# A change to a kernel

A Trainium2 kernel in raw Bass. Each change is traced through the code before it is run; then its result is given, and at the end why.

## The inputs

The reference program's inputs, by name, type and shape:

~~~text
x: float32 [512, 1024]
src: int32 [8192]
dst: int32 [8192]
L0_gnn_W_hh: float32 [2048, 1024]
L0_gnn_b_hh: float32 [1024]
L0_gnn_W_oo: float32 [2048, 1024]
L0_gnn_b_oo: float32 [1024]
L0_gnn_W_ho: float32 [2048, 1024]
L0_gnn_b_ho: float32 [1024]
L0_gnn_W_a: float32 [1024, 1]
L0_gnn_b_a: float32 [1]
L0_gnn_W_hn: float32 [2048, 1024]
L0_gnn_b_hn: float32 [1024]
L0_gnn_W_on: float32 [2048, 1024]
L0_gnn_b_on: float32 [1024]
L1_gnn_W: float32 [1024, 1024]
L1_gnn_b: float32 [1024]
~~~

## The kernel

This version passes the check below. Parts that the changes do not touch are left out, as marked.

~~~python
from contextlib import ExitStack
import concourse.bass as bass
from concourse import mybir
P = 128
FB = 512
ALU = mybir.AluOpType
ACT = mybir.ActivationFunctionType
AX = mybir.AxisListType
F32 = mybir.dt.float32
F32R = mybir.dt.float32r
U16 = mybir.dt.uint16
BF16 = mybir.dt.bfloat16
# ... lines 13 to 15 left out
E_HH, E_OO = 256, 1280
NH = 128
EPS = 1e-5
TINY = 1e-30
BIG = 1e30
def gnn_kernel(nc, x, src, dst, W_hh, b_hh, W_oo, b_oo, W_ho, b_ho, W_a, b_a,
               W_hn, b_hn, W_on, b_on, W1t, b1, out):
    N, D = x.shape
    E = src.shape[0]
    NM = N // P
    KT = D // P
    NN = D // FB
    ET = E // P
    T_HH, T_OO = E_HH // P, E_OO // P
    T_HO = ET - T_HH - T_OO
    EARLY = T_HH + T_OO
    assert NM == 4 and KT == 8 and NN == 2 and N == FB and NH == P
    with ExitStack() as ctx:
        def sem(name):
            return ctx.enter_context(nc.semaphore(name))
        BASE = 16512
        assert BASE >= nc.sbuf_base
        at = {}
        def sb(name, shape, dt, size=None, over=None, shift=0):
            width = mybir.dt.size(dt)
            for n in shape[1:]:
                width *= n
            if over is None:
                off = at.get("end", BASE)
                at["end"] = off + -(-(size or width) // 32) * 32
            else:
                off = at[over] + shift
            at[name] = off
            return nc.alloc_sbuf_tensor_at(name, shape, dt, offset=off)
        actT_h = sb("actT_h", [P, KT, N], F32R)
        actT_l = sb("actT_l", [P, KT, N], F32R)
        hrow = sb("hrow", [P, NM, D], F32)
        ring_h = sb("ring_h", [P, KT, FB], F32R)
        ring_l = sb("ring_l", [P, KT, FB], F32R)
        RAW = 8
        raw = sb("raw", [P, RAW, FB], F32)
        GB = 8
        gath = sb("gath", [P, GB, D], F32)
        logit_d = sb("logit_d", [P, 3, NM, N], F32)
        count_d = sb("count_d", [P, 3, NM, N], U16)
        OS = 4
        G, TC = 8, 7
# ... lines 63 to 76 left out
        code = sb("code", [ET, 1], F32)
        GROUPS = {g: -(-ET // g) for g in (G, TC)}
        pow8 = sb("pow8", [1, G, G + 3], F32)
# ... lines 80 to 85 stand in the diff
        tabl_i = sb("tabl_i", [P, ET, 2], U32)
        hh_i = sb("hh_i", [P, 2 * T_HH], I32)
        lgh = sb("lgh", [P, T_HH, NN], F32)
# ... lines 89 to 98 left out
        nmx = sb("nmx", [P, NM], F32)
        den3 = sb("den3", [P, NM, 3], F32)
        den = sb("den", [P, NM], F32)
# ... lines 102 to 107 stand in the diff
        rs_t = sb("rs_t", [P, NM], F32)
# ... lines 109 to 116 stand in the diff
        attT_l = sb("attT_l", [P, NM, N], F32R, over="logit_d", shift=8 * NM * N)
        mask_b = [sb("mask_ho", [P, NM, N], BF16, over="bias2"),
                  sb("mask_oo", [P, NM, N], BF16, over="bias2", shift=4 * D),
# ... lines 120 to 123 left out
        ps = ctx.enter_context(nc.psum_tensor("ps", [P, 8, FB], F32))
        tab_a = nc.dram_tensor("tab_a", [2 * N, D], F32).ap()
        tab_b = nc.dram_tensor("tab_b", [2 * N, D], F32).ap()
        h_d = nc.dram_tensor("h_d", [N, D], F32).ap()
# ... lines 128 to 132 left out
        s_raw = [sem(f"raw_loaded{i}") for i in range(RAW)]
        s_high = sem("w_high_ready")
        s_low = sem("w_low_ready")
        s_slot = sem("w_slots_free")
        s_bank = sem("table_banks_done")
        s_copied = sem("table_banks_free")
# ... lines 139 to 143 left out
        s_gconst = sem("consts_made")
        s_v = sem("vector_chain")
        s_rsin = sem("rsqrt_input")
        s_root = sem("square_roots")
        s_h = sem("h_rows")
        s_hd = sem("h_stored")
        s_hrow = sem("h_reloaded")
# ... lines 151 to 160 stand in the diff
        s_tl = sem("transposed_low")
        s_idxT = sem("edges_transposed")
        s_spanok = sem("edge_blocks_ready")
        s_idxok = sem("edges_ready")
        s_ga = [sem(f"gathered_src{i}") for i in range(GB)]
        s_g = [sem(f"gathered{i}") for i in range(GB)]
        s_cdone = sem("counts_ready")
        s_ccopy = sem("counts_copied")
        s_edge = sem("gather_slots_free")
# ... lines 170 to 175 stand in the diff
        s_exp = sem("exp_done")
        s_rden = sem("row_sums_ready")
        s_att = sem("attention_ready")
# ... lines 179 to 191 left out
        def passes(hi, lo, mh, ml):
            return ((hi, mh), (hi, ml), (lo, mh))
        block = ctx.enter_context(nc.Block())
# ... lines 195 to 204 stand in the diff
        TP_H = KT
        TP_ATT = TP_H + NM
        TP_Z = TP_ATT + KT
        def chunk_done(eng, q):
            eng.wait_ge(s_slot, KT + q * KT + KT)
        @block.sync
        def _(sp):
# ... lines 212 to 219 stand in the diff
            load_chunk(W_ho, 0, 0, 0)
            for m in range(NM):
                sp.wait_ge(s_h, m + 1)
                sp.dma_start(h_d[m * P:(m + 1) * P, :], hrow[:, m, :]).then_inc(s_hd, 16)
# ... lines 224 to 226 left out
            for n in range(NN):
                for half in range(2):
                    load_chunk(W_hh, half * D, n, CH_HH + 2 * n + half)
# ... lines 230 to 243 stand in the diff
                    i = n * NM + m
                    sp.wait_ge(s_out, i + 1)
                    sp.dma_start(out[m * P:(m + 1) * P, n * FB:(n + 1) * FB], topsum[:, m, n * FB:(n + 1) * FB]).then_inc(s_outst[i], 16)
            for i in range(2 * NM):
                sp.wait_ge(s_outst[i], 16)
        @block.gpsimd
        def _(pool):
            nc.gpsimd.iota(iota_f[:, :], [[1, N]], base=0, channel_multiplier=0,
                           allow_small_or_imprecise_dtypes=True).then_inc(s_gconst, 1)
# ... lines 253 to 255 left out
            nc.gpsimd.affine_select(out=ident[:, :], in_=ident[:, :], compare_op=ALU.not_equal, fill=1.0,
                                    base=0, pattern=[[-1, P]], channel_multiplier=1).then_inc(s_gconst, 1)
            pool.wait_ge(s_gconst, 3)
            nc.gpsimd.tensor_copy(ident_b[:, :], ident[:, :]).then_inc(s_gconst, 1)
            nc.gpsimd.iota(rowid[:, :], [[P, NM]], base=0, channel_multiplier=1,
                           allow_small_or_imprecise_dtypes=True).then_inc(s_gconst, 1)
            for j in range(G):
# ... lines 263 to 268 stand in the diff
            pool.dma_start(ba[:, :], b_a.rearrange("(a d) -> a d", a=1).partition_broadcast(P)).then_inc(s_const, 16)
            def bias(place, b):
                pool.dma_start(bias2[:, place, :], b.rearrange("(a d) -> a d", a=1).partition_broadcast(P)).then_inc(s_bias, 16)
# ... lines 272 to 274 left out
            pool.wait_ge(s_hd, 16 * NM)
# ... lines 276 to 292 left out
            def gather_add(q, kinds):
                c = USE[q, 0]
                pool.wait_ge(s_ga[c % GB], c // GB * 16 + 16)
                pool.indirect_dma_start(out=gath[:, c % GB, :], out_offset=None, in_=tab_b[0:kinds * N, :],
                                        in_offset=bass.IndirectOffsetOnAxis(ap=tabl_i[:, q, 1:2], axis=0),
                                        compute_op=ALU.add).then_inc(s_g[c % GB], 16)
# ... lines 299 to 301 left out
            def kinds_of(q):
                return 1 if q < T_HO else 2
            LAG = 2
# ... lines 305 to 311 stand in the diff
            pool.wait_ge(s_copied, NM + NM * 4)
            for q in range(FIRST):
                if q in PLAIN:
                    gather_dst(q, 1)
                else:
                    gather_add(q, 1)
            bias(0, b_hh)
            for q in range(FIRST, TG):
                if q == T_HO:
                    tables_landed(2)
                gather_src(q, kinds_of(q))
                if q in PLAIN:
                    gather_dst(q, kinds_of(q))
                if q - LAG >= FIRST and q - LAG not in PLAIN:
                    gather_add(q - LAG, kinds_of(q - LAG))
            for q in range(TG - LAG, TG):
                if q not in PLAIN:
                    gather_add(q, 2)
            pool.wait_ge(s_ohu, OS + 2 * ET)
            for i in range(4):
                pool.wait_ge(s_st[i], 16 * (len(TABLES) + 2))
# ... lines 333 to 341 left out
        def bank_done(eng, q, m):
            if m < NM - 1:
                eng.wait_ge(s_bank, TABLES.index(q) * (NM - 1) + m + 1)
            else:
                chunk_done(eng, q)
        FIRST_COUNTS, LOOP_COUNTS = 1, 3
        COUNT_AT = {(4, 0): (48,), (4, 1): (49,), (4, 2): (50,), (4, 3): (51,), (4, 6): (52, 53), (4, 7): (54, 55),
                    (5, 2): (56, 57), (5, 3): (58, 59), (5, 4): (60, 61), (5, 7): (62, 63)}
# ... lines 350 to 381 stand in the diff
        def _(act):
            for j, e in enumerate((src, dst)):
                rows = e.rearrange("(t p) -> t p", p=P)
                to = 0
                for first, n in ((EARLY, T_HO), (T_HH, T_OO), (0, T_HH)):
                    act.dma_start(rows_i[to:to + n, j, :], rows[first:first + n, :]).then_inc(s_idx, 16)
# ... lines 388 to 395 left out
            for m in range(NM):
                act.wait_ge(s_norm, m + 1)
                nc.scalar.activation(hrow[:, m, :], hrow[:, m, :], ACT.Relu).then_inc(s_h, 1)
            def high(dst, b, count):
                act.wait_ge(s_tp, count)
                nc.scalar.copy(dst, ps[:, b, :]).then_inc(s_th, 1)
# ... lines 402 to 409 stand in the diff
                nc.scalar.copy(count_d[:, t, :, :], ps[:, 0:NM, :]).then_inc(s_ccopy, 1)
            def table(q, m):
                n, r = q % NN, (N if q >= CH_OO else 0) + m * P
# ... lines 413 to 426 left out
            def copy_top(c):
                chunk_done(act, CH_EDGE + c)
                for m in NODE[0][c][3]:
# ... lines 430 to 433 left out
                    nc.scalar.copy(stage[:, i % 4, :], ps[:, NM + m, :]).then_inc(s_copied, 1)
                    act.wait_ge(s_copied, NM + len(TABLES) * NM + i + 1)
                    act.dma_start(top_d[m * P:(m + 1) * P, n * FB:(n + 1) * FB], stage[:, i % 4, :]).then_inc(s_st[i % 4], 16)
            def logit_parts(q):
                act.wait_ge(s_oh, ET + ORDER[q] + 1)
                s = SLOT[q]
                for i in (1, 2, 0):
                    ins = nc.scalar.mul(onehot[:, s, 1 + i, :], onehot[:, s, 1, :], lgs[:, i, q:q + 1])
# ... lines 442 to 468 stand in the diff
            for q in range(CH_EDGE + 4):
                edge_chunk(q)
            for p in LAST_SUMS:
                logit_parts(p)
            q = CH_EDGE + 4
            act.wait_ge(s_edge, TG + GB)
            act.wait_ge(s_hrow, 16 * NM)
# ... lines 476 to 478 left out
            for k in range(NM):
                for t in range(3):
                    nc.scalar.activation(logit_d[:, t, k, :], logit_d[:, t, k, :], ACT.Exp,
                                         bias=nmx[:, k:k + 1]).then_inc(s_exp, 1)
            for k in range(NM):
                act.wait_ge(s_rden, k + 1)
                nc.scalar.mul(logit_d[:, 0, k, :], logit_d[:, 0, k, :], rden[:, k:k + 1]).then_inc(s_att, 1)
                if k == 0:
                    copy_top(3)
            for k in range(NM):
                high(attT_h[:, k, :], k, TP_H + k + 1)
# ... lines 490 to 499 stand in the diff
            q += 4
            rounds(q * KT, (q + 1) * KT)
            root(2)
            for m in range(NM):
                act.wait_ge(s_norm, NM + m + 1)
                nc.scalar.activation(hrow_h[:, m, :], topsum[:, m, :], ACT.Relu).then_inc(s_hr_h, 1)
            for k in range(KT):
                high(actT_h[:, k, :], k, TP_Z + k + 1)
            rounds((q + 1) * KT, (q + 2) * KT)
        @block.tensor
# ... lines 510 to 516 stand in the diff
                    skip_runtime_bounds_check_because="the codes are packed on the chip, 3 bits each")[1][0]
            def accumulate(code, t, s, parts):
                lo = code >> (3 * t)
                def block(j):
                    for i in range(parts):
                        mm = nc.tensor.matmul(ps[:, bass.ds((lo + j) & 3, 1), :].rearrange("p a n -> p (a n)"),
# ... lines 523 to 532 left out
            def open_masked(t, made):
                pe.wait_ge(s_mask, made)
                for b in range(NM):
                    nc.tensor.matmul(ps[:, b, :], ident_b[:, :], mask_b[t][:, b, :], start=True, stop=False, skip_group_check=True)
            def close_banks(done):
                for b in range(NM):
                    mm = nc.tensor.matmul(ps[:, b, :], zeros_r[:, 0:P], zeros_r[:, :], start=False, stop=True, skip_group_check=True)
                mm.then_inc(done, 1)
            pe.wait_ge(s_h, NM)
            for k in range(KT):
                for m in range(NM):
                    mm = nc.tensor.transpose(ps[:, k, m * P:(m + 1) * P], hrow[:, m, k * P:(k + 1) * P], ident[:, :])
                mm.then_inc(s_tp, 1)
            pe.wait_ge(s_tl, TP_H)
            pe.wait_ge(s_idxT, 1)
            for j in range(3):
                nc.tensor.transpose(ps[:, 0, j * ET:(j + 1) * ET], rows_f[:, j, :], ident[0:ET, 0:ET])
            nc.tensor.transpose(ps[0:1, 1, 0:ET], code[:, :], ident[0:ET, 0:ET]).then_inc(s_idxT, 1)
            def product(b, pairs):
# ... lines 552 to 562 stand in the diff
                        for i, (w, v) in enumerate(passes(actT_h[:, k, m * P:(m + 1) * P], actT_l[:, k, m * P:(m + 1) * P],
                                                          ring_h[:, k, :], ring_l[:, k, :])):
                            mm = nc.tensor.matmul(ps[:, first + m, :], w, v, start=(k == 0 and i == 0),
                                                  stop=(k == KT - 1 and i == 2))
                        if counted and k == KT - 1 and m < NM - 1:
                            mm.then_inc(s_bank, 1)
# ... lines 569 to 576 stand in the diff
                    reg[0] = codes(g0 + k // 4, G)
                for j in range(2):
                    t = 2 * k + j
                    pe.wait_ge(s_oh, g0 * G + t + 1)
                    accumulate(reg[0], t % G, t % OS, 1)
# ... lines 582 to 593 left out
            def hh_transposes(k):
                if k in (5, 7):
                    if k == 5:
                        pe.wait_ge(s_spanok, 1)
                        for i in range(2 * T_HH):
                            pe.wait_ge(s_hg[i], 16)
# ... lines 600 to 606 stand in the diff
                                mm = nc.tensor.transpose(ps[:, b, c:c + P], gath[:, NM + 2 * t + f // KT, f % KT * P:(f % KT + 1) * P], ident[:, :])
                        mm.then_inc(s_ftp, 1)
# ... lines 609 to 663 stand in the diff
            for c, (_, _, _, ms) in enumerate(NODE[0]):
                free = None
                if waits[c]:
                    free = lambda m: pe.wait_ge(s_copied, waits[c] + (m if c == 0 else 0))
                chunk(q + c, NM, ms, free, before=lambda k: sums(SUMS_AT.get((q + c, k), ())))
            sums(LAST_SUMS)
            pe.wait_ge(s_kfree, 3 * NM)
            q += 4
            for m in range(NM):
                pe.wait_ge(s_att, m + 1)
                for k in range(NM):
                    mm = nc.tensor.transpose(ps[:, k, m * P:(m + 1) * P], logit_d[:, 0, m, k * P:(k + 1) * P], ident[:, :])
# ... lines 676 to 679 left out
            for f in range(KT):
                if f == 1:
                    pe.wait_ge(s_copied, base + 8)
                if f == 3:
                    pe.wait_ge(s_adj, 1)
                    for m in range(NM):
                        for k in range(NM):
                            mm = nc.tensor.matmul(ps[:, 6, m:m + 1], adj[:, k, m * P:(m + 1) * P], ones[:, :], start=(k == 0), stop=(k == NM - 1))
                    mm.then_inc(s_deg, 1)
                if f == 6:
                    pe.wait_ge(s_dinv, 1)
                    for m in range(NM):
                        for k in range(NM):
                            mm = nc.tensor.matmul(ps[:, 7, m:m + 1], adj[:, k, m * P:(m + 1) * P], dinv[:, k:k + 1], start=(k == 0), stop=(k == NM - 1))
# ... lines 694 to 699 left out
            pe.wait_ge(s_tl, TP_Z)
            for c, (_, _, n, ms) in enumerate(NODE[1][:3]):
                chunk(q + c, n * NM, ms)
# ... lines 703 to 709 stand in the diff
                    if m == NM - 1:
                        mm.then_inc(s_slot, 1)
                    elif k == KT - 1:
                        mm.then_inc(s_updbank, 1)
# ... lines 714 to 716 left out
            for k in range(NM):
                pe.wait_ge(s_hr_l, NM + k + 1)
                for f in range(NM):
                    c = slice(f * P, (f + 1) * P)
                    for i, (w, v) in enumerate(passes(hrow_h[:, k, c], hrow_l[:, k, c], adj_h[:, k, :], adj_l[:, k, :])):
                        mm = nc.tensor.matmul(ps[:, f, :], w, v, start=(k == 0 and i == 0), stop=(k == NM - 1 and i == 2))
                    if k == NM - 1:
                        mm.then_inc(s_tp, 1)
# ... lines 725 to 728 left out
            pe.wait_ge(s_tl, TP_Z + KT)
            chunk(q, 0, range(NM))
# ... lines 731 to 737 stand in the diff
                mm.then_inc(s_lastbank, 1)
        @block.vector
        def _(dve):
            dve.sem_inc(s_low, RAW)
            dve.sem_inc(s_copied, NM)
            dve.sem_inc(s_edge, GB)
            chain = [0]
            def step(ins):
                chain[0] += 1
                ins.then_inc(s_v, 1)
                dve.wait_ge(s_v, chain[0])
# ... lines 749 to 778 left out
            for m in range(NM):
                norm(m, gath[:, m, :], hrow[:, m, :]).then_inc(s_norm, 1)
            def low(dst, high, b, count):
# ... lines 782 to 788 stand in the diff
            step(nc.vector.tensor_scalar(span_b[:, :], span[:, :], float(P), None, ALU.is_ge))
            for b in range(2, NM):
# ... lines 791 to 794 left out
            nc.vector.scalar_tensor_tensor(out=code[:, :], in0=code[:, :], scalar=4.0, in1=span_b[:, 0:1], op0=ALU.mult, op1=ALU.add)
            nc.vector.tensor_scalar(rows_f[:, 2, :], rows_f[:, 1, :], base[:, 0:1], None, ALU.subtract).then_inc(s_idxT, 1)
# ... lines 797 to 803 stand in the diff
                for m in range(NM):
                    bank_done(dve, q, m)
                    dve.wait_ge(s_st[m], TABLES.index(q) * 16)
                    nc.vector.tensor_tensor(stage[:, m, :], ps[:, NM + m, :], bias2[:, 0 if q < CH_OO else 1, q % NN * FB:(q % NN + 1) * FB],
                                            ALU.add).then_inc(s_copied, 1)
            sums = [0]
            def edge(q):
                c = USE[q, 0]
                if q in PLAIN:
                    d = USE[q, 1]
                    dve.wait_ge(s_ga[c % GB], c // GB * 16 + 16)
                    dve.wait_ge(s_ga[d % GB], d // GB * 16 + 16)
                    nc.vector.tensor_tensor(gath[:, c % GB, :], gath[:, c % GB, :], gath[:, d % GB, :], ALU.add).then_inc(s_sum, 1)
                    sums[0] += 1
                    dve.wait_ge(s_sum, sums[0])
                else:
# ... lines 820 to 829 stand in the diff
                    if t == 0:
                        dve.wait_ge(s_hhc, n + 1)
# ... lines 832 to 850 left out
            def logit_onehots(q):
                dve.wait_ge(s_ohu, SLOT_FREE[q])
                for j, e in ((0, 0), (1, 2)):
# ... lines 854 to 862 stand in the diff
                    dve.wait_ge(s_kind, 1)
                nc.vector.tensor_scalar(mask_b[t][:, :, :], count_d[:, t, :, :], 0.0, -BIG, ALU.is_equal, ALU.mult).then_inc(s_mask, 1)
            def copy_kind(t):
# ... lines 866 to 872 stand in the diff
            dve.wait_ge(s_idxT, 2)
            step(nc.vector.tensor_copy(code_row[:, 0:ET], ps[0:1, 1, 0:ET]))
# ... lines 875 to 880 left out
            nc.vector.tensor_copy(node_f[:, :, :].rearrange("p t j -> p j t"),
                                  ps[:, 0, 0:3 * ET].rearrange("p (j t) -> p j t", j=3)).then_inc(s_spanok, 1)
            dve.wait_ge(s_spanok, 1)
            for a, b, t in ((0, T_HO, 0), (T_HO, TG, 1)):
                step(nc.vector.tensor_scalar(tabl_f[:, a:b, :], node_f[:, a:b, 0:2], float(t * N), None, ALU.add))
# ... lines 886 to 905 stand in the diff
                        hh_edges(q // 2 - 3)
                    if FIRST_COUNTS <= q < FIRST_COUNTS + LOOP_COUNTS:
                        for t in (2 * k, 2 * k + 1):
                            count_onehots((q - FIRST_COUNTS) * 2 * KT + t, t % OS)
                    for t in COUNT_AT.get((q, k), ()):
                        count_onehots(t, t % OS)
                    if (q, k) in INVERSE_AT:
# ... lines 913 to 924 stand in the diff
                        logit_onehots(p)
            for p in LAST_EDGES:
# ... lines 927 to 931 left out
            dve.wait_ge(s_kfree, 3 * NM)
# ... lines 933 to 941 left out
            for k in range(NM):
                for t in range(3):
                    dve.wait_ge(s_exp, 3 * k + t + 1)
                    ins = nc.vector.tensor_tensor_reduce(out=logit_d[:, t, k, :], in0=logit_d[:, t, k, :], in1=count_d[:, t, k, :],
                                                         scale=1.0, scalar=TINY if t == 0 else 0.0, op0=ALU.mult, op1=ALU.add,
# ... lines 947 to 960 left out
            for k in range(NM):
                ins = nc.vector.scalar_tensor_tensor(out=adj[:, k, :], in0=iota_f[:, :], scalar=rowid[:, k:k + 1],
# ... lines 963 to 976 left out
            def update(c):
                _, _, n, ms = NODE[1][c]
# ... lines 979 to 1062 left out
~~~

## The check

Each version is built for the chip and then run in the instruction-level simulator with its race detector on. The run must end, and the outputs must be finite and agree with the reference within bounds. A version can fail by a data race, a semaphore race, a deadlock, NaN or inf, wrong values, a read of memory that it has not written, or a refusal by the build. The simulator fills memory that was never written with NaN and refuses most reads of bytes that still belong to an earlier tile.

## Change 1, to the kernel above

~~~diff
--- before.py
+++ after.py
@@ -80,6 +80,9 @@
         code_row = sb("code_row", [1, ET + G], F32)
         code_w = sb("code_w", [1, ET + G], F32)
         pack_f = sb("pack_f", [1, G + 3], F32)
+        if at["end"] - at["pow8"] < 4 * N // 2:
+            at["end"] = at["pow8"] + 4 * N // 2
+        newton = sb("newton", [P, N // 2], F32, over="pow8")
         pack_i = {g: sb(f"pack{g}_i", [1, GROUPS[g]], I32) for g in (G, TC)}
         node_f = sb("node_f", [P, ET, 3], F32)
         tabl_f = sb("tabl_f", [P, ET, 2], F32, over="logit_d", shift=20 * P)
@@ -102,6 +105,7 @@
         rden = sb("rden", [P, NM], F32)
         rowid = sb("rowid", [P, NM], F32)
         ones = sb("ones", [P, 1], F32)
+        minus = sb("minus", [P, 1], F32)
         var_e = sb("var_e", [P, NM], F32)
         rs_in = sb("rs_in", [P, NM], F32)
         rs_root = sb("rs_root", [P, NM], F32)
@@ -109,8 +113,8 @@
         dinv = sb("dinv", [P, NM], F32)
         wrow = sb("wrow", [P, NM], F32)
         assert at["end"] <= nc.sbuf_usable_end
-        featT_h = sb("featT_h", [P, 2 * KT, E_HH], F32R, over="hrow")
-        featT_l = sb("featT_l", [P, 2 * KT, E_HH], F32R, over="logit_d")
+        actT = sb("actT", [P, KT, N], F32, over="hrow")
+        featT = sb("featT", [P, 2 * KT, E_HH], F32, over="logit_d")
         hrow_h = sb("hrow_h", [P, NM, D], F32R, over="gath")
         hrow_l = sb("hrow_l", [P, NM, D], F32R, over="gath", shift=4 * NM * D)
         attT_h = sb("attT_h", [P, NM, N], F32R, over="logit_d", shift=4 * NM * N)
@@ -151,10 +155,10 @@
         s_hidx = sem("hh_edges_loaded")
         s_hg = [sem(f"hh_rows_gathered{i}") for i in range(2 * T_HH)]
         s_ftp = sem("hh_transposed_banks")
-        s_fth = sem("hh_transposed_high")
-        s_ftl = sem("hh_transposed_low")
+        s_ft = sem("hh_rows_ready")
         s_hhc = sem("hh_banks_done")
         s_hhd = sem("hh_banks_read")
+        s_whole = sem("h_whole")
         s_norm = sem("h_normed")
         s_tp = sem("transposed_banks")
         s_th = sem("transposed_high")
@@ -170,6 +174,7 @@
         s_sum = sem("edge_rows_summed")
         s_oh = sem("onehots_ready")
         s_ohu = sem("onehot_slots_free")
+        s_seed = sem("inverse_seeds")
         s_kind = sem("kind_counted")
         s_kfree = sem("kind_banks_free")
         s_mx = sem("row_max_ready")
@@ -195,10 +200,14 @@
         CH_HH, CH_OO, CH_EDGE = 4, 8, 12
         TABLES = (0, 1, 2, 3, 8, 9, 10, 11)
         TG = T_HO + T_OO
+        def is_split(q):
+            return not CH_HH <= q < CH_EDGE
+        def nth_split(q):
+            return q if q < CH_HH else q - (CH_EDGE - CH_HH)
         hn, on = (W_hn, (0,)), (W_on, (1, 2, 3))
         NODE = [[(w, r, n, ms) for (w, ms), n in order]
                 for r, order in ((0, ((on, 0), (hn, 0), (hn, 1), (on, 1))), (D, ((hn, 0), (hn, 1), (on, 0), (on, 1))))]
-        PLAIN = [q for q in range(T_HO + T_OO) if q % 2]
+        PLAIN = [q for q in range(T_HO + T_OO) if q % 3]
         USES = [(q, e) for q in range(TG) for e in ((0, 1) if q in PLAIN else (0,))]
         USE = {u: c for c, u in enumerate(USES)}
         ADDED = {q: sum(1 for p in range(q + 1) if p not in PLAIN and USE[p, 0] % GB == USE[q, 0] % GB) for q in range(TG)}
@@ -212,8 +221,12 @@
             for m in range(NM):
                 sp.dma_start(gath[:, m, :], x[m * P:(m + 1) * P, :]).then_inc(s_x[m], 16)
             def load(w, row, n, q, k):
-                sp.wait_ge(s_low, q * KT + k + 1)
-                sp.dma_start(raw[:, k % RAW, :], w[bass.ds(row + k * P, P), n * FB:(n + 1) * FB]).then_inc(s_raw[k % RAW], 16)
+                if q:
+                    if is_split(q - 1):
+                        sp.wait_ge(s_low, RAW + nth_split(q - 1) * KT + k + 1)
+                    else:
+                        sp.wait_ge(s_slot, KT + (q - 1) * KT + k + 1)
+                sp.dma_start(raw[:, k % RAW, :], w[row + k * P:row + (k + 1) * P, n * FB:(n + 1) * FB]).then_inc(s_raw[k % RAW], 16)
             def load_chunk(w, row, n, q):
                 for k in range(KT):
                     load(w, row, n, q, k)
@@ -230,14 +243,13 @@
             for half in range(2):
                 for n in range(NN):
                     load_chunk(W_oo, half * D, n, CH_OO + 2 * half + n)
-            chunk_done(sp, CH_HH + 3)
-            sp.wait_ge(s_hd, 16 * NM)
-            for m in range(NM):
-                sp.dma_start(hrow[:, m, :], h_d[m * P:(m + 1) * P, :]).then_inc(s_hrow, 16)
             q = CH_EDGE
             for w, row, n in [c[:3] for c in NODE[0] + NODE[1]] + [(W1t, 0, n) for n in range(NN)]:
-                for k in range(KT):
-                    load(w, row, n, q, k)
+                load_chunk(w, row, n, q)
+                if q == CH_EDGE:
+                    sp.wait_ge(s_hd, 16 * NM)
+                    for m in range(NM):
+                        sp.dma_start(hrow[:, m, :], h_d[m * P:(m + 1) * P, :]).then_inc(s_hrow, 16)
                 q += 1
             for n in range(NN):
                 for m in range(NM):
@@ -263,6 +275,7 @@
                 nc.gpsimd.memset(pow8[:, j, :], float(8 ** j)).then_inc(s_gconst, 1)
             nc.gpsimd.memset(code_row[:, :], 0.0).then_inc(s_gconst, 1)
             nc.gpsimd.memset(ones[:, :], 1.0).then_inc(s_gconst, 1)
+            nc.gpsimd.memset(minus[:, :], -1.0).then_inc(s_gconst, 1)
             for m in range(NM):
                 pool.wait_ge(s_x[m], 16)
             pool.dma_start(wa_b[:, :], W_a.rearrange("d a -> a d").partition_broadcast(P)).then_inc(s_const, 16)
@@ -305,7 +318,7 @@
             FIRST = 5
             for i in range(4):
                 pool.wait_ge(s_st[i], 32)
-            pool.wait_ge(s_ftp, 2 * KT // 2)
+            pool.wait_ge(s_ftp, KT)
             for q in range(FIRST):
                 gather_src(q, 1)
             tables_landed(1)
@@ -350,32 +363,34 @@
         COUNTED_AT = {(4, 5): 0, (5, 6): 1, (6, 1): 2}
         HH_TILES = (TG, TG + 1)
         SUMS_AT = {(8, 4): HH_TILES[:1], (8, 5): HH_TILES[1:]}
-        SUMS_AT |= {(9 + i, 1 + k): (i * TC + k,) for i in range(3) for k in range(TC)}
-        SUMS_AT |= {(12, k): (21 + 2 * k, 22 + 2 * k) for k in range(KT)}
-        SUMS_AT |= {(13, 1 + k): (37 + k,) for k in range(TC)}
-        SUMS_AT |= {(14, k): (44 + k,) for k in range(KT)}
-        SUMS_AT |= {(15, 2): (52,), (15, 3): (53, 54), (15, 4): (55, 56), (15, 5): (57,), (15, 6): (58,)}
+        SUMS_AT |= {(9, k): (2 * k - 2, 2 * k - 1) for k in range(1, KT)}
+        SUMS_AT |= {(10, k): (14 + 2 * k, 15 + 2 * k) for k in range(KT)}
+        SUMS_AT |= {(11, k): (28 + 2 * k, 29 + 2 * k) for k in range(1, KT)}
+        SUMS_AT |= {(12, k): (44 + k,) for k in range(KT)}
+        SUMS_AT |= {(14, 2): (52,), (14, 5): (53,), (15, 2): (54,), (15, 3): (55,), (15, 4): (56,), (15, 6): (57,), (15, 7): (58,)}
         LAST_SUMS = (59, 60, 61)
         SUMS = [q for at_ in sorted(SUMS_AT) for q in SUMS_AT[at_]] + list(LAST_SUMS)
         assert sorted(SUMS) == list(range(ET))
         ORDER = {q: i for i, q in enumerate(SUMS)}
-        EDGE_AT = {(5, 1): 0, (5, 5): 1, (6, 0): 2, (6, 2): 3, (6, 4): 4, (6, 6): 5, (7, 0): 6, (7, 2): 7, (7, 4): 8, (7, 6): 9}
-        EDGE_AT |= {(8 + i, k): 10 + i * KT + k for i in range(5) for k in range(KT)}
-        EDGE_AT |= {(13, 1): 50, (13, 3): 51, (13, 5): 52, (13, 6): 53, (13, 7): 54, (14, 1): 55, (14, 3): 56, (14, 5): 57, (14, 6): 58}
+        EDGES_AT = {(5, 2 * i): (i,) for i in range(4)}
+        EDGES_AT |= {(c, k): (4 + 6 * (c - 6) + i,) for c in (6, 7) for i, k in enumerate((0, 1, 3, 4, 6, 7))}
+        EDGES_AT |= {(c, k): tuple(16 + 12 * (c - 8) + k + k // 2 + i for i in range(1 + k % 2)) for c in (8, 9) for k in range(KT)}
+        EDGES_AT |= {(10, k): (40 + k,) for k in range(KT)} | {(11, 2 * i): (48 + i,) for i in range(4)}
+        EDGES_AT |= {(13, 4): (52,), (13, 7): (53,), (14, 3): (54,), (14, 6): (55,), (15, 0): (56,), (15, 2): (57,), (15, 4): (58,)}
         LAST_EDGES = (59, 60, 61)
-        assert sorted(EDGE_AT.values()) + list(LAST_EDGES) == list(range(TG))
-        SPLIT_AT = {(8, 2): (TG, ET), (8, 7): (0, 7), (9, 7): (7, 14), (10, 7): (14, 21), (11, 7): (21, 37), (12, 7): (37, 44),
-                    (13, 7): (44, 52), (14, 7): (52, 59)}
+        assert [q for at_ in sorted(EDGES_AT) for q in EDGES_AT[at_]] + list(LAST_EDGES) == list(range(TG))
+        SPLIT_AT = {(8, 2): (TG, ET), (8, 7): (0, 14), (9, 7): (14, 30), (10, 7): (30, 44), (11, 7): (44, 52),
+                    (14, 0): (52, 54), (15, 0): (54, 57), (15, 5): (57, 59)}
         SLOT, SLOT_FREE, user = {}, {}, {s: ET - OS + s for s in range(OS)}
-        for at_ in sorted(SUMS_AT):
-            for q in SUMS_AT[at_]:
-                SLOT[q] = at_[1] % OS if 9 <= at_[0] < 12 else ORDER[q] % OS
-        for q in LAST_SUMS:
-            SLOT[q] = ORDER[q] % OS
         for i, q in enumerate(SUMS):
-            SLOT_FREE[q] = OS + user[SLOT[q]] + 1
-            user[SLOT[q]] = ET + i
+            SLOT[q] = i % OS
+            SLOT_FREE[q] = OS + user[i % OS] + 1
+            user[i % OS] = ET + i
         KIND_ENDS = {TG + 1: 2, T_HO - 1: 0, TG - 1: 1}
+        SEEDS_AT = {(6, 2): ((0, 4),), (6, 3): ((0, 5),), (6, 5): ((1, 4),), (6, 6): ((1, 5),), (7, 0): ((2, 4),), (7, 1): ((2, 5),),
+                    (8, 0): ((0, 0), (0, 1)), (8, 1): ((0, 2), (0, 3)), (8, 2): ((1, 0), (1, 1)), (8, 3): ((1, 2), (1, 3)),
+                    (8, 6): ((2, 0), (2, 1)), (8, 7): ((2, 2), (2, 3))}
+        SEED_NO = {p: i + 1 for i, p in enumerate(p for at_ in sorted(SEEDS_AT) for p in SEEDS_AT[at_])}
         def is_a(q):
             return q // NN % 2 == 0
         @block.scalar
@@ -402,8 +417,8 @@
             for k in range(KT):
                 high(actT_h[:, k, :], k, k + 1)
             def round_w(q, k):
-                act.wait_ge(s_raw[k % RAW], (q * (KT // RAW) + k // RAW) * 16 + 16)
-                act.wait_ge(s_slot, q * KT + k + 1)
+                act.wait_ge(s_raw[k % RAW], q * 16 + 16)
+                act.wait_ge(s_slot, (CH_HH if q == CH_EDGE else q) * KT + k + 1)
                 nc.scalar.copy(ring_h[:, k, :], raw[:, k % RAW, :]).then_inc(s_high, 1)
             def counts(t):
                 act.wait_ge(s_cdone, t + 1)
@@ -442,27 +457,46 @@
                 ins.then_inc(s_part, 1)
             def rounds(p, end):
                 for i in range(p, end):
-                    round_w(i // KT, i % KT)
-            AHEAD = 2
-            def hh_high(j):
+                    if is_split(i // KT):
+                        round_w(i // KT, i % KT)
+            def seed(f, j):
+                t, h = divmod(j, 2)
+                place = logit_d[:, t, 2 * h:2 * h + 2, :]
+                if f == 0:
+                    if j == 0:
+                        chunk_done(act, CH_OO - 1)
+                    nc.scalar.activation(place, count_d[:, t, 2 * h:2 * h + 2, :], ACT.Relu, bias=minus[:, :]).then_inc(s_seed, 1)
+                else:
+                    act.wait_ge(s_seed, SEED_NO[f - 1, j])
+                    if f == 1:
+                        nc.scalar.activation(place, place, ACT.Ln, bias=ones[:, :]).then_inc(s_seed, 1)
+                    else:
+                        nc.scalar.activation(place, place, ACT.Exp, scale=-1.0).then_inc(s_seed, 1)
+            AHEAD, NODE_AHEAD = 2, 6
+            def hh_rows(j):
                 act.wait_ge(s_ftp, j + 1)
-                nc.scalar.copy(featT_h[:, 2 * j:2 * j + 2, :].rearrange("p a b -> p (a b)"), ps[:, j % NM, :]).then_inc(s_fth, 1)
+                nc.scalar.copy(featT[:, 2 * j:2 * j + 2, :].rearrange("p a b -> p (a b)"), ps[:, j % NM, :]).then_inc(s_ft, 1)
             def edge_chunk(q):
                 for k in range(KT):
-                    if q * KT + k + AHEAD < (CH_EDGE + 4) * KT:
-                        rounds(q * KT + k + AHEAD, q * KT + k + AHEAD + 1)
+                    i = q * KT + k
+                    if i + AHEAD < CH_HH * KT:
+                        rounds(i + AHEAD, i + AHEAD + 1)
+                    if i + NODE_AHEAD >= CH_EDGE * KT:
+                        rounds(i + NODE_AHEAD, i + NODE_AHEAD + 1)
                     if (q, k) == (1, 2):
                         for j in range(KT):
-                            hh_high(j)
+                            hh_rows(j)
                     if k == (2 if q == 1 else 0) and q:
                         if q > CH_EDGE:
                             copy_top(q - 1 - CH_EDGE)
                         elif q - 1 in TABLES and is_a(q - 1):
                             copy_a(q - 1)
-                    if k == 2 and q - 1 in TABLES and not is_a(q - 1):
+                    if k == 1 and q - 1 in TABLES and not is_a(q - 1):
                         store_b(q - 1)
                     if (q, k) in COUNTED_AT:
                         counts(COUNTED_AT[q, k])
+                    for f, j in SEEDS_AT.get((q, k), ()):
+                        seed(f, j)
                     for p in SUMS_AT.get((q, k), ()):
                         logit_parts(p)
             rounds(0, AHEAD)
@@ -490,10 +524,10 @@
             for k in range(KT):
                 if k == 3:
                     root(1)
-                if k < 4:
+                if NODE_AHEAD <= k < 4:
                     round_w(q, k)
                 high(actT_h[:, k, :], k, TP_ATT + k + 1)
-            rounds(q * KT + 4, (q + 1) * KT)
+            rounds(q * KT + max(NODE_AHEAD, 4), (q + 1) * KT)
             act.wait_ge(s_adj, 1)
             nc.scalar.copy(adj_h[:, :, :], adj[:, :, :]).then_inc(s_adjs, 1)
             rounds((q + 1) * KT, (q + 4) * KT)
@@ -510,7 +544,7 @@
         def _(pe):
             pe.sem_inc(s_slot, KT)
             pe.sem_inc(s_ohu, OS)
-            pe.wait_ge(s_gconst, 7 + G)
+            pe.wait_ge(s_gconst, 8 + G)
             def codes(g, size):
                 return nc.values_load_multi_w_load_instructions(
                     pack_i[size][0:1, bass.ds(g, 1)], engines=[mybir.EngineType.PE], min_val=0, max_val=8 ** size - 1,
@@ -552,11 +586,11 @@
                 for i, (w, v) in enumerate(pairs):
                     mm = nc.tensor.matmul(ps[:, b, :], w, v, start=(i == 0), stop=(i == len(pairs) - 1))
                 return mm
-            def chunk(q, first, ms, bank_free=None, before=None, after=None, counted=False):
+            def chunk(q, first, ms, bank_free=None, before=None, after=None, counted=False, nth=None):
                 for k in range(KT):
                     if before:
                         before(k)
-                    pe.wait_ge(s_low, RAW + q * KT + k + 1)
+                    pe.wait_ge(s_low, RAW + (nth_split(q) if nth is None else nth) * KT + k + 1)
                     for m in ms:
                         if k == 0 and bank_free:
                             bank_free(m)
@@ -569,8 +603,8 @@
                     mm.then_inc(s_slot, 1)
                     if after:
                         after(k)
-            def edge_chunk(q, i, before=None, after=None):
-                chunk(q, NM, range(NM), lambda m: pe.wait_ge(s_copied, i * NM + m + 1), before, after, counted=True)
+            def edge_chunk(q, before=None, after=None):
+                chunk(q, NM, range(NM), lambda m: pe.wait_ge(s_copied, q * NM + m + 1), before, after, counted=True, nth=q)
             reg = [None]
             def count_tiles(g0, k):
                 if k % 4 == 0:
@@ -600,7 +634,7 @@
                     for b in range(NM):
                         j = b + (0 if k == 5 else NM)
                         if k == 7:
-                            pe.wait_ge(s_ftl, b + 1)
+                            pe.wait_ge(s_ft, b + 1)
                         for f in (2 * j, 2 * j + 1):
                             for t in range(T_HH):
                                 c = f % 2 * E_HH + t * P
@@ -609,55 +643,62 @@
             def hh_chunk(n, half):
                 q = CH_HH + 2 * n + half
                 for k in range(KT):
-                    pe.wait_ge(s_low, RAW + q * KT + k + 1)
+                    pe.wait_ge(s_raw[k], 16 * q + 16)
                     f = half * KT + k
                     for t in range(T_HH):
                         b = NM + 2 * n + t
                         if half == 0 and k == 0:
                             pe.wait_ge(s_copied, 4 * NM + 2 * n + t + 1)
-                        for i, (w, v) in enumerate(passes(featT_h[:, f, t * P:(t + 1) * P], featT_l[:, f, t * P:(t + 1) * P],
-                                                          ring_h[:, k, :], ring_l[:, k, :])):
-                            mm = nc.tensor.matmul(ps[:, b, :], w, v, start=(f == 0 and i == 0), stop=(f == 2 * KT - 1 and i == 2))
+                        mm = nc.tensor.matmul(ps[:, b, :], featT[:, f, t * P:(t + 1) * P], raw[:, k, :], start=(f == 0), stop=(f == 2 * KT - 1))
                         if f == 2 * KT - 1 and t == 0:
                             mm.then_inc(s_hhc, 1)
                     mm.then_inc(s_slot, 1)
                     later_counts(q, k)
+            def oo_chunk(q):
+                i = TABLES.index(q)
+                for k in range(KT):
+                    sums(SUMS_AT.get((q, k), ()))
+                    pe.wait_ge(s_raw[k], 16 * q + 16)
+                    for m in range(NM):
+                        if k == 0:
+                            pe.wait_ge(s_copied, i * NM + m + 1)
+                            if q == CH_OO:
+                                pe.wait_ge(s_hhd, m + 1)
+                        mm = nc.tensor.matmul(ps[:, NM + m, :], actT[:, k, m * P:(m + 1) * P], raw[:, k, :], start=(k == 0), stop=(k == KT - 1))
+                        if k == KT - 1 and m < NM - 1:
+                            mm.then_inc(s_bank, 1)
+                    mm.then_inc(s_slot, 1)
             def add_logits(q, place, s, order):
                 pe.wait_ge(s_part, order + 1)
                 accumulate(reg[0], place, s, 3)
-            def uniform_sums(i, k):
-                if k == 1:
-                    reg[0] = codes(i, TC)
-                if k:
-                    add_logits(i * TC + k - 1, k - 1, k % OS, 2 + i * TC + k - 1)
             def sums(tiles):
                 for q in tiles:
                     if q == TG:
+                        pe.wait_ge(s_ccopy, 3)
                         open_masked(2, 1)
+                    if q == 0:
+                        pe.wait_ge(s_kfree, NM)
+                        open_masked(0, 2)
                     if q == T_HO:
                         pe.wait_ge(s_kfree, 2 * NM)
                         open_masked(1, 3)
-                    if q % TC == 0 or q in (21, T_HO, TG):
+                    if q % TC == 0 or q in (T_HO, TG):
                         reg[0] = codes(q // TC, TC)
                     add_logits(q, q % TC, SLOT[q], ORDER[q])
                     if q in KIND_ENDS:
                         close_banks(s_kind)
-            edge_chunk(0, 0, before=hh_transposes)
-            pe.wait_ge(s_ftl, KT)
+            edge_chunk(0, before=hh_transposes)
+            pe.wait_ge(s_ft, KT)
             open_banks()
             with pe.Fori(0, LOOP_COUNTS) as c:
-                edge_chunk(c + FIRST_COUNTS, c + FIRST_COUNTS, after=lambda k: count_tiles(c * 2, k))
+                edge_chunk(c + FIRST_COUNTS, after=lambda k: count_tiles(c * 2, k))
             reg[0] = codes(48 // G, G)
             for n in range(NN):
                 for half in range(2):
                     hh_chunk(n, half)
-            pe.wait_ge(s_hhd, 2 * T_HH)
-            pe.wait_ge(s_ccopy, 3)
-            edge_chunk(CH_OO, 4, before=lambda k: sums(SUMS_AT.get((CH_OO, k), ())))
-            pe.wait_ge(s_kfree, NM)
-            open_masked(0, 2)
-            with pe.Fori(0, 3) as i:
-                edge_chunk(i + CH_OO + 1, i + 5, before=lambda k: uniform_sums(i, k))
+            pe.wait_ge(s_whole, KT)
+            for q in range(CH_OO, CH_EDGE):
+                oo_chunk(q)
             q = CH_EDGE
             base = NM + NM * len(TABLES)
             waits = (base - NM + 1, None, base + 4, None)
@@ -703,7 +744,7 @@
             q += 3
             for m in NODE[1][3][3]:
                 for k in range(KT):
-                    pe.wait_ge(s_low, RAW + q * KT + k + 1)
+                    pe.wait_ge(s_low, RAW + nth_split(q) * KT + k + 1)
                     for i, (w, v) in enumerate(passes(actT_h[:, k, m * P:(m + 1) * P], actT_l[:, k, m * P:(m + 1) * P],
                                                       ring_h[:, k, :], ring_l[:, k, :])):
                         mm = nc.tensor.matmul(ps[:, NM + m, :], w, v, start=(k == 0 and i == 0), stop=(k == KT - 1 and i == 2))
@@ -731,7 +772,7 @@
             for m in range(NM):
                 pe.wait_ge(s_out, m + 1)
                 for k in range(KT):
-                    pe.wait_ge(s_low, RAW + (q + 1) * KT + k + 1)
+                    pe.wait_ge(s_low, RAW + nth_split(q + 1) * KT + k + 1)
                     for i, (w, v) in enumerate(passes(actT_h[:, k, m * P:(m + 1) * P], actT_l[:, k, m * P:(m + 1) * P],
                                                       ring_h[:, k, :], ring_l[:, k, :])):
                         mm = nc.tensor.matmul(ps[:, m, :], w, v, start=(k == 0 and i == 0), stop=(k == KT - 1 and i == 2))
@@ -782,7 +823,7 @@
                 dve.wait_ge(s_th, count)
                 nc.vector.tensor_tensor(dst, ps[:, b, :], f32(high), ALU.subtract).then_inc(s_tl, 1)
             dve.wait_ge(s_idx, 96)
-            dve.wait_ge(s_gconst, 7 + G)
+            dve.wait_ge(s_gconst, 8 + G)
             step(nc.vector.tensor_copy(rows_f[:, 0:2, :], rows_i[:, :, :]))
             nc.vector.tensor_reduce(span[:, 0:1], rows_f[:, 1, :], AX.X, ALU.min)
             step(nc.vector.tensor_reduce(span[:, 1:2], rows_f[:, 1, :], AX.X, ALU.max))
@@ -797,7 +838,7 @@
             for k in range(KT):
                 low(actT_l[:, k, :], actT_h[:, k, :], k, k + 1)
             def low_w(q, k):
-                dve.wait_ge(s_high, q * KT + k + 1)
+                dve.wait_ge(s_high, nth_split(q) * KT + k + 1)
                 nc.vector.tensor_tensor(ring_l[:, k, :], raw[:, k % RAW, :], f32(ring_h[:, k, :]), ALU.subtract).then_inc(s_low, 1)
             def copy_b(q):
                 dve.wait_ge(s_bias, 32)
@@ -820,10 +861,6 @@
                     dve.wait_ge(s_g[c % GB], ADDED[q] * 16)
                 nc.vector.scalar_tensor_tensor(out=gath[:, c % GB, :], in0=gath[:, c % GB, :], scalar=0.0, in1=wa_b[:, :],
                                                op0=ALU.max, op1=ALU.mult, accum_out=lg[:, q:q + 1]).then_inc(s_edge, 1)
-            def hh_low(j):
-                dve.wait_ge(s_fth, j + 1)
-                nc.vector.tensor_tensor(featT_l[:, 2 * j:2 * j + 2, :].rearrange("p a b -> p (a b)"), ps[:, j % NM, :],
-                                        f32(featT_h[:, 2 * j:2 * j + 2, :]).rearrange("p a b -> p (a b)"), ALU.subtract).then_inc(s_ftl, 1)
             def hh_edges(n):
                 dve.wait_ge(s_bias, 48)
                 for t in range(T_HH):
@@ -854,9 +891,13 @@
                     ins = nc.vector.tensor_scalar(onehot[:, SLOT[q], j, :], iota_f[:, :], node_f[:, q, e:e + 1], None, ALU.is_equal)
                 ins.then_inc(s_oh, 1)
             def inverse_counts(t, k):
-                dve.wait_ge(s_ccopy, t + 1)
-                step(nc.vector.tensor_scalar(logit_d[:, t, k, :], count_d[:, t, k, :], 1.0, None, ALU.max))
-                nc.vector.reciprocal(logit_d[:, t, k, :], logit_d[:, t, k, :])
+                dve.wait_ge(s_seed, SEED_NO[2, t * 2 + k // 2])
+                for h in range(2):
+                    c = slice(h * N // 2, (h + 1) * N // 2)
+                    step(nc.vector.scalar_tensor_tensor(out=newton[:, :], in0=count_d[:, t, k, c], scalar=1.0, in1=logit_d[:, t, k, c],
+                                                        op0=ALU.max, op1=ALU.mult))
+                    step(nc.vector.scalar_tensor_tensor(out=logit_d[:, t, k, c], in0=newton[:, :], scalar=2.0, in1=logit_d[:, t, k, c],
+                                                        op0=ALU.subtract, op1=ALU.mult))
             def make_mask(t):
                 dve.wait_ge(s_ccopy, t + 1)
                 if t == 0:
@@ -866,7 +907,7 @@
                 dve.wait_ge(s_kind, (2, 3, 1)[t])
                 for k in range(NM):
                     nc.vector.tensor_tensor_reduce(out=logit_d[:, t, k, :], in0=ps[:, k, :], in1=logit_d[:, t, k, :],
-                                                   scale=1.0, scalar=-BIG, op0=ALU.mult, op1=ALU.max,
+                                                   scale=-1.0, scalar=-BIG, op0=ALU.mult, op1=ALU.max,
                                                    accum_out=mx3[:, t, k:k + 1]).then_inc(s_kfree, 1)
             for k in range(KT):
                 low_w(0, k)
@@ -886,20 +927,23 @@
             nc.vector.tensor_copy(tabl_i[:, 0:TG, :], tabl_f[:, 0:TG, :]).then_inc(s_idxok, 1)
             for k in range(5):
                 low_w(1, k)
-            dve.wait_ge(s_idxok, 1)
-            for j in range(KT):
-                hh_low(j)
+            dve.wait_ge(s_hd, 16 * NM)
+            dve.wait_ge(s_tl, TP_H)
+            for k in range(KT):
+                nc.vector.tensor_tensor(actT[:, k, :], f32(actT_h[:, k, :]), f32(actT_l[:, k, :]), ALU.add).then_inc(s_whole, 1)
             MASK_AT = {(8, 1): 2, (8, 7): 0, (13, 2): 1}
-            INVERSE_AT = {(5, 7): (2, 0), (6, 3): (2, 1), (6, 7): (2, 2), (7, 3): (2, 3)}
-            INVERSE_AT |= dict(zip([(c, k) for c in range(8, 12) for k in (3, 6)], [(t, k) for t in range(2) for k in range(NM)]))
+            INVERSE_AT = {(7, 4 + k): (2, k) for k in range(NM)}
+            INVERSE_AT |= {(9 + t, 2 * k): (t, k) for t in range(2) for k in range(NM)}
             dve.wait_ge(s_const, 32)
             for q in range(1, CH_EDGE + 4):
                 for k in range(KT):
                     i = q * KT + k
-                    ahead = (i + 1,) if q > 1 else (i + 5,) if k < 3 else (i + 1,) if k == 7 else ()
+                    if i < CH_HH * KT - 1:
+                        ahead = (i + 5,) if i < KT + 3 else (i + 1,) if i >= 2 * KT - 1 else ()
+                    else:
+                        ahead = (i + 5,) if CH_EDGE * KT <= i + 5 < (CH_EDGE + 4) * KT else ()
                     for a in ahead:
-                        if a < (CH_EDGE + 4) * KT:
-                            low_w(a // KT, a % KT)
+                        low_w(a // KT, a % KT)
                     if k == 0 and q <= CH_EDGE and q - 1 in TABLES and not is_a(q - 1):
                         copy_b(q - 1)
                     if (q, k) in ((CH_HH + 2, 0), (CH_OO, 0)):
@@ -913,12 +957,12 @@
                         inverse_counts(*INVERSE_AT[q, k])
                     if (q, k) == (8, 7):
                         copy_kind(2)
+                    if (q, k) == (13, 1):
+                        copy_kind(0)
                     if (q, k) in MASK_AT:
                         make_mask(MASK_AT[q, k])
-                    if (q, k) == (15, 1):
-                        copy_kind(0)
-                    if (q, k) in EDGE_AT:
-                        edge(EDGE_AT[q, k])
+                    for p in EDGES_AT.get((q, k), ()):
+                        edge(p)
                     if (q, k) in SPLIT_AT:
                         split_logits(*SPLIT_AT[q, k])
                     for p in SUMS_AT.get(divmod(i + 1, KT), ()):
~~~

### Trace

**Step 1. The diff, hunk by hunk.**
- `newton` is laid over `pow8`, with `at["end"]` raised to 1024 bytes past it. `minus` is a new [P,1].
- `actT` (F32) lies over `hrow` and `featT` (F32) over `logit_d`. The featT_h/featT_l pair goes.
- `s_ft`, `s_whole` and `s_seed` are new. `s_fth` and `s_ftl` go.
- `is_split`/`nth_split` renumber `s_low` and `s_high`. PLAIN becomes `q % 3`.
- `load` waits on `s_low` or `s_slot`. The `hrow` reload moves after chunk 12's loads.
- Pool adds a memset of `minus` and waits on `s_ftp` for KT.
- The schedule tables are rewritten and SEEDS_AT is added.
- ACT gains `seed` and `hh_rows`, with NODE_AHEAD 6.
- PE runs hh and oo chunks in plain fp32 from `raw`.
- DVE adds `actT`, replaces the reciprocal by Newton steps, and flips the sign in `copy_kind`.

**Step 2. Raw slots.** Is a slot overwritten early? Chunk 4 slot k waits `s_low` ≥ 8+24+k+1, which is the low pass of chunk 3. Chunk 5 waits `s_slot` ≥ 8+32+k+1, which is PE done with chunk 4 slot k. Chunk 12 waits 8+88+k+1. Chunk 13 waits `s_low` ≥ 8+32+k+1, as `nth_split(12)` is 4. PE waits `s_raw[k]` ≥ 16q+16 with one load in flight per slot. Each reader is covered by the load's own wait.

**Step 3. Ring and look-ahead.** `round_w(12,k)` waits `s_slot` ≥ 33+k: initial 8, three chunks, then chunk 3's item k, so the ring slot is free. ACT starts chunk 12 at (11,2), needing raw (12,0), hence PE at (11,0). DVE takes (12,0) at (11,3). At (11,7) ACT needs PE (11,5), whose parts ACT made at (11,5). On the last trip, (15,7) rounds (16,5), needing PE (15,5), whose tiles 54 to 56 ACT has already scaled. No cycle appears.

**Step 4. `actT` over `hrow`.** Both are 16384 bytes. DVE writes after `s_hd` ≥ 64 and `s_tl` ≥ 8, so stores and transposes are over. The reload follows a load that waited for `s_slot` of chunk 11, k=7, and PE's last `actT` read is there. PE waits `s_whole` ≥ 8 before oo. Ordered.

**Step 5. Sums and edges.** The (8,7) split takes tiles 0 to 13; sums at (9,1..7) use 0 to 13. The (10,7) split takes 30 to 43; edges by (10,7) reach 47. The (15,0) split takes 54 to 56 after edge 56 at (15,0). Sum 52 at (14,2) waits `s_kfree` ≥ 8, given by `copy_kind(0)` at (13,1) after kind 0 closes at (12,7). The counts agree.

**Step 6. Newton arithmetic.** The seed is exp(-ln(relu(c-1)+1)), that is 1/max(c,1). The two steps give (max(c,1)·y − 2)·y, a negative inverse, and `scale=-1.0` restores the sign. `newton` spans 1024 bytes; pow8 352, code_row 288, code_w 288 and pack_f 64 (padded) make 992, so `pack_i` starts at or after 1024. The values are right.

**Step 7. `featT` over `logit_d`, against `tabl_f`.** `tabl_f` sits at bytes 2560 to 3071 of `logit_d` (64·2·4 = 512). `hh_rows(1)` writes featT[2:4], bytes 2048 to 4095. DVE reads `tabl_f` in the copy that increments `s_idxok`. Formerly DVE wrote the overlay itself after `dve.wait_ge(s_idxok, 1)`; that wait is removed and ACT now writes. ACT waits only `s_ftp` ≥ 2. PE raises that after `s_spanok` ≥ 1 and `s_hg`, and `s_spanok` is incremented before the `tabl_f` writes. The remaining path is Pool's hh gathers, in left-out lines that may or may not wait for `s_idxok`. Nothing printed orders the pair, so this is possible but not certain.

**Step 8. The `seed` buffers.** `logit_d` t=2 begins at byte 16384, just past `featT` (16·256·4 = 16384). So seeds j=4 and 5 during chunk 6 do not touch it. For j=0, `chunk_done(act, CH_OO - 1)` covers the last PE read of `featT` in chunk 7; j=1 to 3 follow it on ACT. `minus` is written before PE's `8 + G` wait, and ACT follows PE through `s_tp`. No overlap and no unset bias.

**Step 9. What `seed` reads.** Is `count_d` complete when the first seed reads it?
- Writer: COUNTED_AT has (6,1): 2, so ACT runs `counts(2)`: `nc.scalar.copy(count_d[:, t, :, :], ps[:, 0:NM, :]).then_inc(s_ccopy, 1)`.
- Reader: SEEDS_AT has (6,2): (0,4), so j=4 gives t=2, h=0, and ACT runs `nc.scalar.activation(place, count_d[:, 2, 0:2, :], ACT.Relu, bias=minus[:, :])`.

For f == 0 the only wait is the `j == 0` one, skipped at j=4. Between the two on ACT: rounds at i = 49 and 50 do nothing (51 ≥ 32 and 56 < 96); copy_a is for k=0 and store_b at q=6 does not apply, as 5 is not in TABLES; no SUMS_AT entry has q=6. So the two ACT instructions are adjacent, with no wait on `s_ccopy` ≥ 3.

**Step 10. Does queue order close it?** The Trainium skill's PSUM page calls ScalarE's queue strict FIFO, which is issue order. Its VectorE page reports that a same-engine read after write with no semaphore can be stale, and includes a ScalarE accumulator output used by the next operation as scale. The kernel treats ACT likewise: seeds with f ≥ 1 do `act.wait_ge(s_seed, SEED_NO[f - 1, j])`, although the writer is ACT. The f == 0 read of `count_d` has no such wait.

**Step 11. Other seeds.** Seed (0,5) at (6,3) also lacks one. Seed (1,4) at (6,3) sits before (0,5)? SEEDS_AT gives (6,3): (0,5) and (6,5): (1,4), so no earlier wait covers it. For t=0 and t=1 the reads come at (8,0) or later, after `chunk_done` and DVE and PE progress, so they are likely covered.

**Step 12. Weighing.** The unordered read of `count_d[:, 2]` right after its own copy is present on every schedule. The possible `featT`/`tabl_f` overlap is earlier in the run but rests partly on unseen Pool lines. Both are accesses nothing printed orders, so the forecast is a data race. Values, space and progress otherwise look sound; passing needs same-engine order on ACT to count as completion.

Verdict before the run: it fails with a data race (chance of passing: 14 in 100).

### Result

The version failed with a data race.

~~~text
RaceCondition: Single-core race (core 0)
WRITE(featT_109) without proper synchronization with prior op READ(tabl_f_81) which is DVE instruction #60, but this WRITE is only synchronized with DVE instructions through #57.
Prior Instruction I-9219 : DVE TensorCopy wait:S[vector_chain]>=30 out=[dt.uint32@tabl_i_82_set:[[128, 128], [1, 124]]] in=[dt.float32@tabl_f_81_set:[[128, 128], [1, 124]]]  update:S[edges_ready]++1
Current Instruction I-1155 : ACT TensorCopy wait:S[hh_transposed_banks]>=2 out=[dt.float32@featT_109_set+512:[[4096, 128], [1, 512]]] in=[dt.float32@ps_set+512:[[4096, 128], [1, 512]]]  update:S[hh_rows_ready]++1
~~~

## Trying a fix

Step 7 found this: the write is `hh_rows(1)`, I-1155, into `featT` at element 512; the prior read is DVE #60, I-9219, of `tabl_f`, while ACT knows DVE only through #57. ACT needs `s_idxok` ≥ 1. Step 9's unwaited `count_d` read gets `s_ccopy` ≥ 3.

~~~diff
--- before.py
+++ after.py
@@ -464,4 +464,5 @@
                 place = logit_d[:, t, 2 * h:2 * h + 2, :]
                 if f == 0:
+                    act.wait_ge(s_ccopy, 3)
                     if j == 0:
                         chunk_done(act, CH_OO - 1)
@@ -485,4 +486,5 @@
                         rounds(i + NODE_AHEAD, i + NODE_AHEAD + 1)
                     if (q, k) == (1, 2):
+                        act.wait_ge(s_idxok, 1)
                         for j in range(KT):
                             hh_rows(j)
~~~

The increment of `s_idxok` sits on the last read of `tabl_f`, and DVE reaches it without any `featT` row, so the wait orders the overlay without a cycle. All three count copies precede the first seed on ACT, so 3 is reachable. No count or space changes. What remains is a fault hidden behind the first, in the rewritten schedule, the fp32 accuracy or left-out lines. Chance of passing: 82 in 100.

The patched version deadlocked.

~~~text
DeadlockException: Deadlock detected!
simulate(): machine quiescent with 23 timeline(s) still parked — deadlock:
  core 0 I-10060: parked on SemWait { wait: SyncWait { sync_type: semaphore, id: 168, ant_name: Some("gathered5"), wait_mode: sem_ge_imm, wait_value: Some(48), wait_reg: None }, receive_overhead_ns: 7 }
  core 0 I-10062: parked on DeviceAcquire { device: Engine { engine: DVE, component: WAIT_STAGE }, role: OTHER, parts: DeviceParts { mask: 65535, mode: 0 } }
  core 0 I-10063: parked on DeviceAcquire { device: Engine { engine: DVE, component: WAIT_STAGE }, role: OTHER, parts: DeviceParts { mask: 65535, mode: 0 } }
  core 0 I-10065: parked on DeviceAcquire { device: Engine { engine: DVE, component: WAIT_STAGE }, role: OTHER, parts: DeviceParts { mask: 65535, mode: 0 } }
[cut]
~~~

### A second try, on top of the first

The first fault is gone and one that it hid now shows. DVE is parked on `gathered5` ≥ 48, the third add into slot 5. Under `q % 3`, tile 3a has use 5a, so slot 5 holds added tiles 3, 27 and 51: this is `edge(51)` at (11,6). Pool issues `gather_add(51)` only at q = 53, behind `tables_landed(2)` at q = `T_HO` = 52. By its name and place that likely waits for chunks 8 to 11 to be stored, and DVE makes `copy_b(11)` only at (12,0): a cycle. Before the change 51 was plain, and added tile 50 had its edge at (13,1). Pool has to issue lagging adds of tiles below `T_HO` before that wait, once each. This keeps the new split and schedule, which need tile 51 by (11,7).

~~~diff
--- before.py
+++ after.py
@@ -332,9 +332,12 @@
             for q in range(FIRST, TG):
                 if q == T_HO:
+                    for p in range(T_HO - LAG, T_HO):
+                        if p not in PLAIN:
+                            gather_add(p, kinds_of(p))
                     tables_landed(2)
                 gather_src(q, kinds_of(q))
                 if q in PLAIN:
                     gather_dst(q, kinds_of(q))
-                if q - LAG >= FIRST and q - LAG not in PLAIN:
+                if q - LAG >= FIRST and q - LAG not in PLAIN and not T_HO <= q < T_HO + LAG:
                     gather_add(q - LAG, kinds_of(q - LAG))
             for q in range(TG - LAG, TG):
~~~

`gather_add(51)` now needs only its own source gather, already issued, and the first tables. Tile 50 is plain, so one add moves and the guard stops a second one; the totals of `s_g` stay. Later adds, 54, 57 and 60, need slots freed by edges scheduled earlier. A fault in chunks 12 to 16, the fp32 accuracy or left-out waits could still show. Chance of passing: 82 in 100.

The patched version passed the check.

The run confirms that the patched version completes with outputs in bounds; it was not run on a chip. The wait on `s_idxok` cures the reported race, and the earlier `gather_add(51)` cures the deadlock. The body of `tables_landed` is not printed. What it waits for is inferred from its name and place; the pass bears out that `gather_add(51)` had to be issued ahead of it. The `s_ccopy` ≥ 3 hunk was not tested alone, so its need is unproven. Given up: ACT's `hh_rows` may no longer start before the `tabl_i` copy.

## Why change 1 failed

The rule that decides the race, from the message and the Trainium skill's architecture page, is that unsynchronised engines touching the same memory are a real hazard. Before the change DVE wrote this overlay itself, in `hh_low`, after `dve.wait_ge(s_idxok, 1)`. The change removed that wait and gave the write to ACT, whose wait on `s_ftp` reaches back only to `s_spanok`, raised before the `tabl_f` additions. A chip could thus copy overwritten values into `tabl_i`.

The deadlock has its own rule. An engine's instruction stream is taken in order, so an operation that another engine awaits must not sit behind a wait for that engine's later work. Before the change tile 51 was plain and Pool gathered both its rows before `tables_landed(2)`. Tile 50, the added one, had its edge only after chunk 12, when DVE had already made its last table copy.

The trace in hindsight. The forecast was right, but the verdict rested first on another pair, `count_d[:, 2]` in steps 9 to 12. The reported pair is step 7's, with its bytes and the removed wait correct; step 12 ranked it second as "possible". Step 7's doubt over the left-out Pool lines is settled: they give ACT no order past DVE #57.

Step 12's "progress otherwise look sound" is false, as the first try's deadlock shows. Step 3 looked for a cycle only through the ring, the raw slots and the scaled tiles, and step 5 compared edges with splits and sums but not with Pool's gathers. Neither followed `PLAIN` into Pool's loop, where `LAG` puts `gather_add(51)` behind `tables_landed(2)`.

Whether the checker objects to the `count_d` read is still not known: the first report stopped before it, and every later run had the wait in place. In the patched version `act.wait_ge(s_ccopy, 3)` comes before each f == 0 seed, so step 11's "likely covered" for t=0 and t=1 need not be relied on.

To carry over. When a change moves the write of an overlaid buffer to another engine, list each old reader and writer of those bytes. Check that what the new writer waits for comes after that access, and not only after an earlier instruction of the same engine. When it also changes which work is issued late, check that no lagging operation falls behind a wait for something its consumer does afterwards.
